# A change to a kernel

A Trainium2 kernel in raw Bass. Each change is traced through the code before it is run; then its result is given, and at the end why.

## The inputs

From the reference program:

~~~python
kernel_name = 'mk_adaln_attn_ffn_d1_seqx_r8_1b65b6'
~~~

The reference program's inputs, by name, type and shape:

~~~text
x: float32 [4, 256, 128]
cond_1024: float32 [4, 128]
L0_cond_w_q: float32 [128, 128]
L0_cond_b_q: float32 [128]
L0_cond_w_k: float32 [128, 128]
L0_cond_b_k: float32 [128]
L0_cond_w_v: float32 [128, 128]
L0_cond_b_v: float32 [128]
L0_cond_w_o: float32 [128, 128]
L0_cond_b_o: float32 [128]
L0_cond_w_f1: float32 [128, 512]
L0_cond_b_f1: float32 [512]
L0_cond_w_f2: float32 [512, 128]
L0_cond_b_f2: float32 [128]
L0_cond_w_ada: float32 [128, 768]
L0_cond_b_ada: float32 [768]
L0_attn_W_dq: float32 [128, 32]
L0_attn_W_uq: float32 [32, 128]
L0_attn_W_dkv: float32 [128, 32]
L0_attn_W_uk: float32 [32, 128]
L0_attn_W_uv: float32 [32, 128]
L0_attn_W_o: float32 [128, 128]
L0_cond2_Wx: float32 [128, 512]
L0_cond2_Wh: float32 [128, 512]
L0_cond2_b: float32 [512]
L0_ffn_w1: float32 [128, 512]
L0_ffn_b1: float32 [512]
L0_ffn_w2: float32 [512, 128]
L0_ffn_b2: float32 [128]
~~~

## The kernel

This version passes the check below. Parts that the changes do not touch are left out, as marked.

~~~python
import math
from contextlib import ExitStack
import concourse.bass as bass
from concourse import mybir
ALU = mybir.AluOpType
ACT = mybir.ActivationFunctionType
AX = mybir.AxisListType
F32 = mybir.dt.float32
F16 = mybir.dt.float16
BF16 = mybir.dt.bfloat16
B, S, D, H = 4, 256, 128, 16
HD = D // H
FF = 512
P = 128
HALVES = S // P
TILES = B * HALVES
GROUP = 4
NG = H // GROUP
FC = FF // P
# ... lines 20 to 34 left out
SLOTS = 4
(X_SQ, ARG, IS_SMALL, LN_MINUS, LN_PLUS, N_SQ, ALPHA, V_FACTOR, NORM_SQ, U_NORM,
 XY, TANH_N, Y_FACTOR, Y_SQ, X_WEIGHT, U_WEIGHT, DENOM, F1_FACTOR, ROOT, NEWTON, GUARDED) = range(21)
# ... lines 38 to 45 stand in the diff
BIAS_ROWS = BF16_PARTS * 4
def adaln_attention_lstm_ffn(nc, x, cond, w_q, b_q, w_k, b_k, w_v, b_v, w_o, b_o, w_f1, b_f1, w_f2, b_f2,
                             w_ada, b_ada, W_dq, W_uq, W_dkv, W_uk, W_uv, W_o, Wx, Wh, b_g, w1, b1, w2, b2, out):
    with ExitStack() as ctx:
        def sb(name, shape, dt=F32):
            return ctx.enter_context(nc.sbuf_tensor(name, shape, dt))
        def ps(name, shape, dt=F32):
            return ctx.enter_context(nc.psum_tensor(name, shape, dt))
        def sem(name):
            return ctx.enter_context(nc.semaphore(name))
        ident = sb("ident", [P, P])
        identb = sb("identb", [P, P], BF16)
        identh = sb("identh", [P, P], F16)
        mask = sb("mask", [P, GROUP, P], BF16)
# ... lines 60 to 72 left out
        wf2 = sb("wf2", [P, FC, D])
# ... lines 74 to 76 left out
        w_mla = sb("w_mla", [P, 3, D])
        wo_m = sb("wo_m", [P, D])
        wx = sb("wx", [P, 4, D])
# ... lines 80 to 89 stand in the diff
        b2s = sb("b2s", [1, D])
        x_tb = sb("x_tb", [P, CHUNKS, D])
        x_tm = sb("x_tm", [P, TILES, D])
# ... lines 93 to 102 left out
        qz = sb("qz", [P, H, B * S])
        pairs = qz[:].rearrange("p h n -> p (h n)").bitcast(F16)
        kS, qS = (pairs[:, i * NG * B * S:(i + 1) * NG * B * S].rearrange("p (g n) -> p g n", g=NG) for i in range(2))
        k_pair, q_pair = (pairs[:, i * TILES * H * SLOTS * HD:(i + 1) * TILES * H * SLOTS * HD].rearrange(
            "p (t h s d) -> p (t h) s d", t=TILES, s=SLOTS, d=HD) for i in range(2, 4))
        q_slab = pairs[:, H * B * S:].rearrange("p (h n) -> p h n", h=H)
        vaug = sb("vaug", [P, TILES, H, VP])
        hn = sb("hn", [P, 3, TILES, H])
        p_mla = sb("p_mla", [P, 2, 512])
        p_cond = [a[:].rearrange("p a t h d -> p a (t h d)")[:, i, :] for a in (q_sq, q_tm) for i in range(3)]
        oTs = sb("oTs", [P, 2, S])
        rd = sb("rd", [P, 2, HALVES, GROUP])
        rdm = sb("rdm", [P, 2, GROUP])
# ... lines 116 to 121 left out
        mx = sb("mx", [P, 2, GROUP])
        pt_mla = q_sq[:].rearrange("p a t h d -> p (a t h d)")[:, 1024:2048].rearrange("p (a n) -> p a n", a=2)
        q_tm_flat = q_tm[:].rearrange("p a t h d -> p (a t h d)")
# ... lines 125 to 136 stand in the diff
        o_sb = tb[:, 0:2, :]
        xT = x1_tm[:].rearrange("p t n -> p (t n)")
        oT = qT[:].rearrange("p t n -> p (t n)")
        bank = ps("bank", [P, 8, 512])
# ... lines 141 to 211 left out
        mx_ready = sem("mx_ready")
        mp_ready = sem("mp_ready")
        mt_mm = sem("mt_mm")
        mt_ready = sem("mt_ready")
        mpv_mm = sem("mpv_mm")
        mo_copied = sem("mo_copied")
        mo_turned = sem("mo_turned")
        mo_normed = sem("mo_normed")
        moT_mm = sem("moT_mm")
        moT_ready = sem("moT_ready")
# ... lines 222 to 225 left out
        wox_mm = sem("wox_mm")
        wox_ready = sem("wox_ready")
        x_turned = sem("x_turned")
# ... lines 229 to 241 stand in the diff
        y_ready = sem("y_ready")
        stored = [sem("stored_even"), sem("stored_odd")]
        block = ctx.enter_context(nc.Block())
        qk_f = q_tm[:].rearrange("p a t h d -> p (a t h) d")
        def doubled(a):
            return a.unsqueeze(2).to_broadcast([P, TILES * H, 2, HD])
        x_tiles = x.rearrange("b (h p) d -> p (b h) d", p=P)
        x_steps = x.rearrange("b (c t) d -> b t c d", t=STEPS)
        out_steps = out.rearrange("b (c t) d -> c t b d", t=STEPS)
# ... lines 251 to 259 left out
        UNITS += [(1, g, b, i) for g in range(NG) for b in range(B) for i in range(2)]
        GROUPS = [(half, g, b) for half in range(HALVES) for g in range(NG) for b in range(B)]
# ... lines 262 to 272 stand in the diff
        LAST = len(PIECES) - 1
# ... lines 274 to 279 stand in the diff
            return g if g < FIRST_UNITS else FIRST_UNITS + 2 * (g - FIRST_UNITS) + 1
        def blocks(m):
            half, g, b, i = UNITS[m]
            if half == 0:
                return [(GROUP * g + j, j, 0) for j in range(GROUP)]
            return [(GROUP * g + 2 * i + j, 2 * i + j, kc) for j in range(2) for kc in range(2)]
# ... lines 286 to 288 left out
        def _(sp):
# ... lines 290 to 310 left out
            for w_s, w_d in ((wx, Wx), (wh, Wh)):
                src = w_d.rearrange("k (g n) -> k g n", g=4)
                sp.dma_start(w_s[:, 0, :], src[:, 2, :]).then_inc(ld_rnn, 16)
                sp.dma_start(w_s[:, 1:3, :], src[:, 0:2, :]).then_inc(ld_rnn, 16)
                sp.dma_start(w_s[:, 3, :], src[:, 3, :]).then_inc(ld_rnn, 16)
# ... lines 316 to 319 left out
            sp.dma_start(w1s[:], w1).then_inc(ld_rnn, 16)
            sp.dma_start(b1s[:], column(b1, FC), allow_slow_non_contiguous=True).then_inc(ld_rnn, 16)
            sp.dma_start(w2s[:], w2.rearrange("(c p) d -> p c d", p=P)).then_inc(ld_rnn, 16)
            sp.dma_start(b2s[:], row(b2)).then_inc(ld_rnn, 16)
            for bb in range(B):
                sp.dma_start(x_tb[bb:P:B, :, :], x_steps[bb]).then_inc(ld_xtb, 16)
            sp.wait_ge(zeros, 2)
            for g in range(NG):
                sp.wait_ge(qT_ready, g + 1)
                for j in range(GROUP):
                    rows = slice(SLOTS * HD * j, SLOTS * HD * (j + 1))
                    sp.dma_start(q_slab[rows, GROUP * g + j, :], qS[rows, g, :]).then_inc(slab_group[g], 16)
            sp.wait_ge(bias_part, 2 * BF16_PARTS - 1)
            sp.dma_start(bg_rows[:], bg_parts).then_inc(bias_ready, 16)
            sp.wait_ge(zeros, 3)
            sp.wait_ge(mq_ready, 2)
            for h in range(H):
                sp.dma_start(qz[h * HD:(h + 1) * HD, h, :], flat(qT[h * HD:(h + 1) * HD])).then_inc(qz_group[h // GROUP], 16)
            for p, (c, a, z) in enumerate(PIECES):
                sp.wait_ge(y_ready, p + 1)
                sp.dma_start(out_steps[c, a // B:z // B], o_sb[a:z, c % 2, :]).then_inc(stored[c % 2], 16)
# ... lines 341 to 343 left out
        def _(pool):
            nc.gpsimd.memset(ident[:], 0.0).then_inc(consts, 1)
            nc.gpsimd.memset(mask[:], 0.0).then_inc(consts, 1)
            nc.gpsimd.memset(gate_cols[:], 0.0).then_inc(consts, 1)
            nc.gpsimd.memset(ones[:], 1.0).then_inc(consts, 1)
            pool.wait_ge(consts, 4)
            nc.gpsimd.affine_select(out=ident[:], in_=ident[:], compare_op=ALU.not_equal, fill=1.0, base=0,
                                    pattern=[[-1, P]], channel_multiplier=1).then_inc(consts, 1)
            nc.gpsimd.affine_select(out=mask[:], in_=mask[:], compare_op=ALU.is_ge, fill=MASKED, base=0,
                                    pattern=[[0, GROUP], [-1, P]], channel_multiplier=1).then_inc(consts, 1)
            pool.wait_ge(consts, 5)
            nc.gpsimd.tensor_copy(identb[:], ident[:]).then_inc(consts, 1)
            nc.gpsimd.tensor_copy(identh[:], ident[:]).then_inc(consts, 1)
            nc.gpsimd.memset(vaug[:], 0.0).then_inc(vaug_zero, 1)
            pool.wait_ge(vaug_zero, 1)
            nc.gpsimd.memset(vaug[:, :, :, HD:HD + 1], HEADS_UP).then_inc(zeros, 1)
            for h in range(H):
# ... lines 361 to 367 stand in the diff
            nc.gpsimd.memset(qz[:], 0.0).then_inc(zeros, 1)
            pool.wait_ge(pv_mm, B * NG)
            nc.gpsimd.memset(vaug[:, :, :, HD:HD + 1], 1.0).then_inc(zeros, 1)
            pool.wait_ge(w_ready, 4)
            bias = bg[:].rearrange("a g n -> a (g n)")
            for i in range(BF16_PARTS):
                part = bg_parts[:, 4 * i:4 * i + 4, :].rearrange("a g n -> a (g n)")
                nc.gpsimd.tensor_copy(part, bias).then_inc(bias_part, 1)
                pool.wait_ge(bias_part, 2 * i + 1)
# ... lines 377 to 383 stand in the diff
            act.dma_start(x_tm[:], x_tiles).then_inc(ld_x, 16)
            taken = [0, 0, 0]
            def col(k):
                return small[:, k, :]
            def root(a, y):
# ... lines 389 to 393 left out
                nc.scalar.activation(y, y, ACT.Exp, scale=-0.5).then_inc(roots_out, 1)
            def squared(src):
                for k in range(2):
                    taken[2] += 1
                    act.wait_ge(sq_in, taken[2])
                    ts = slice(TILES // 2 * k, TILES // 2 * (k + 1))
                    nc.scalar.activation(flat(tb[:, ts]), flat(src[:, ts]), ACT.Square).then_inc(sq_out, 1)
            def front_roots(k):
                root(col(ARG), col(ROOT))
                act.wait_ge(ratio_ready, k)
                nc.scalar.activation(col(LN_PLUS), col(ARG), ACT.Ln, bias=1.0)
                nc.scalar.activation(col(LN_MINUS), col(ARG), ACT.Ln, bias=1.0, scale=-1.0).then_inc(ln_ready, 1)
                root(col(ARG), col(ROOT))
            def join_roots(k):
# ... lines 408 to 413 left out
                nc.scalar.activation(col(TANH_N), col(U_NORM), ACT.Tanh).then_inc(tanh_out, 1)
            nc.scalar.preload_act_table_set(LN_EXP)
            for k, (a, z) in enumerate(ADA_PARTS):
                n = z - a
                for i in range(B * n // 512):
                    act.wait_ge(ada_mm, B // 2 * k + i + 1)
                    per = 512 // n
# ... lines 421 to 439 left out
            for g in range(NG):
                act.wait_ge(q_turned, g + 1)
                nc.scalar.activation(qS[:, g, :], bank[:, NG + g, :].bitcast(F16), ACT.Copy).then_inc(qT_ready, 1)
            for w in range(2 * B * NG):
# ... lines 444 to 447 left out
                nc.scalar.activation(p_cond[w % 6], bank[:, 2 * pair:2 * pair + 2, :].rearrange("p k n -> p (k n)"),
                                     ACT.Exp, scale=SCALE / QK_SCALE ** 2).then_inc(exp_done, 1)
# ... lines 450 to 459 left out
            for w in (wx, bg):
                for g0, g1, f in ((0, 3, .5), (3, 4, 1.)):
                    nc.scalar.mul(w[:, g0:g1, :], w[:, g0:g1, :], A_SCALE * f).then_inc(w_ready, 1)
            for g0, g1, f in ((0, 3, .5), (3, 4, 1.)):
# ... lines 464 to 469 stand in the diff
            squared(v_tm)
            root(col(GUARDED), col(V_FACTOR))
# ... lines 472 to 482 left out
            nc.scalar.activation(wox[:].rearrange("p g n -> p (g n)"), bank[:, 5, :], ACT.Copy).then_inc(wox_ready, 1)
# ... lines 484 to 486 left out
            for k in range(2):
                act.wait_ge(mq_mm, k + 1)
                nc.scalar.mul(flat(qT[:, 4 * k:4 * k + 4, :]), bank[:, 2 + k, :], SCALE).then_inc(mq_ready, 1)
# ... lines 490 to 504 stand in the diff
                    act.wait_ge(mpv_mm, m - 1)
                nc.scalar.activation(pt_mla[:, m % 2, :], bank[:, 2 + m % 2, :], ACT.Copy).then_inc(mt_ready, 1)
            for m in range(FIRST_UNITS):
                m_exp(m)
# ... lines 509 to 538 stand in the diff
        @block.vector
        def _(vec):
            counts = {}
            def go(ins, signal=None):
                s = dve if signal is None else signal
                ins.then_inc(s, 1)
                counts[id(s)] = counts.get(id(s), 0) + 1
                return s
            def done(s=dve):
                vec.wait_ge(s, counts[id(s)])
            def step(ins, signal=None):
                done(go(ins, signal))
            V = nc.vector
            def wide(a):
                return a.unsqueeze(2).to_broadcast([P, TILES, D])
            def statistics(src):
                for t in range(TILES):
                    go(V.bn_stats(st6[:, t, :], src[:, t, :]))
                done()
                for t in range(TILES):
                    go(V.bn_aggr(mv[:, t, :], st6[:, t, :]))
                done()
# ... lines 561 to 563 left out
            step(V.tensor_scalar(ada_b[:, D:2 * D], ada_b[:, D:2 * D], 1.0, None, ALU.add))
# ... lines 565 to 665 left out
            for t in range(TILES):
                vec.wait_ge(qkv_mm, t + 1)
                V.scalar_tensor_tensor(q_tm[:, :, t].rearrange("p a h d -> p a (h d)"),
                                       bank[:, 2 + t % 4, 0:3 * D].rearrange("p (a n) -> p a n", a=3), small[:, V_FACTOR, t:t + 1],
                                       bqkv[:], ALU.mult, ALU.add).then_inc(qkv_ready, 1)
# ... lines 671 to 685 left out
            for a in (0, 1):
                V.scalar_tensor_tensor(q_f[:, a * n:a * n + n, :], q_f[:, a * n:a * n + n, :], QK_SCALE,
                                       hn_g[:, a * n:a * n + n].unsqueeze(2).to_broadcast([P, n, HD]), ALU.mult, ALU.mult).then_inc(qk_scaled, 1)
            vec.wait_ge(zeros, 1)
            V.tensor_tensor(vaug[:].rearrange("p t h v -> p (t h) v")[:, :, 0:HD], q_f[:, 2 * n:3 * n, :],
                            hn_g[:, 2 * n:3 * n].unsqueeze(2).to_broadcast([P, TILES * H, HD]), ALU.mult).then_inc(vaug_ready, 1)
            vec.wait_ge(qk_scaled, 2)
            vec.wait_ge(q_high, 1)
            V.tensor_tensor(q_pair[:, :, 2:SLOTS, :], doubled(q_f[:, 0:n, :]), q_pair[:, :, 0:2, :], ALU.subtract).then_inc(q_low, 1)
            vec.wait_ge(k_high, 1)
            V.tensor_tensor(k_pair[:, :, 1:SLOTS:2, :], doubled(q_f[:, n:2 * n, :]), k_pair[:, :, 0:SLOTS:2, :], ALU.subtract).then_inc(k_low, 1)
            for g in range(NG):
                vec.wait_ge(k_turned, g + 1)
                V.tensor_copy(kS[:, g, :], bank[:, g, :].bitcast(F16)).then_inc(kT_ready, 1)
            def o_copy(u):
# ... lines 701 to 703 left out
                V.tensor_copy(oTs[:, u % 2, :], bank[:, 4 + u % 2, 0:S]).then_inc(o_copied, 1)
            def o_norm(u):
                vec.wait_ge(o_turned, u + 1)
                g, bb = divmod(u, B)
                tr = bank[:, 6 + u % 2, 0:S].rearrange("p (h j v) -> p h j v", h=HALVES, j=GROUP)
                step(V.reciprocal(rd[:, u % 2], tr[:, :, :, HD]))
                o4 = o_tm[:].rearrange("p t (g j d) -> p t g j d", g=NG, d=HD)
                V.tensor_tensor(o4[:, HALVES * bb:HALVES * bb + HALVES, g], tr[:, :, :, 0:HD],
                                rd[:, u % 2].unsqueeze(3).to_broadcast([P, HALVES, GROUP, HD]), ALU.mult).then_inc(o_normed, 1)
# ... lines 713 to 733 left out
            for t in range(TILES):
# ... lines 735 to 738 left out
                V.tensor_tensor(f1_tm[t % 2], bank[:, 2 + t % 2, :], bf1_all[:], ALU.add).then_inc(f1_biased, 1)
# ... lines 740 to 747 left out
            for t in range(TILES):
                go(V.scalar_tensor_tensor(ta[:, t, :], bank[:, 6 + t // 4, (t % 4) * P:(t % 4 + 1) * P], small[:, F1_FACTOR, t:t + 1], bf2[:], ALU.mult, ALU.add),
# ... lines 750 to 757 left out
            def m_max(m):
# ... lines 759 to 761 left out
                if m >= 2:
                    vec.wait_ge(mp_ready, m - 1)
                V.tensor_reduce(mx[:, m % 2, 0:512 // n], bank[:, m % 2, :].rearrange("p (j n) -> p j n", n=n), AX.X, ALU.max,
                                negate=True).then_inc(mx_ready, 1)
            def m_weights(m):
# ... lines 767 to 773 stand in the diff
                    vec.wait_ge(mo_turned, g - 1)
                V.tensor_copy(oTs[:, g % 2, 0:P], bank[:, 4, 0:P]).then_inc(mo_copied, 1)
# ... lines 776 to 782 stand in the diff
                                rdm[:, g % 2].unsqueeze(2).to_broadcast([P, GROUP, HD]), ALU.mult).then_inc(mo_normed, 1)
            def m_oT(half):
                vec.wait_ge(moT_mm, half + 1)
                for a, z in ((0, STEPS), (STEPS, P)):
                    V.tensor_copy(oT[:, half * 512 + a * B:half * 512 + z * B].rearrange("p (t b) -> p t b", b=B),
                                  bank[:, 0, :].rearrange("p (b t) -> p t b", b=B)[:, a:z, :]).then_inc(moT_ready, 1)
            m_max(0)
            for m in range(FIRST_UNITS):
                if m + 1 < FIRST_UNITS:
# ... lines 792 to 794 left out
                if m >= 2:
                    m_norm(m - 2)
# ... lines 797 to 803 stand in the diff
                vec.wait_ge(y_mm, p + 1)
# ... lines 805 to 811 stand in the diff
                    yield lambda: m_max(FIRST_UNITS + m)
                if w == 0 and 2 <= m <= SECOND_UNITS + 1:
                    yield lambda: m_weights(FIRST_UNITS + m - 2)
                if w == 1 and m >= 4 and m % 2 == 0 and m <= SECOND_UNITS + 2:
                    yield lambda: m_out(FIRST_UNITS + (m - 4) // 2)
                if w == 1 and m >= 5 and m % 2 == 1 and m <= SECOND_UNITS + 3:
                    yield lambda: m_norm(FIRST_UNITS + (m - 5) // 2)
# ... lines 819 to 839 stand in the diff
        @block.tensor
        def _(pe):
            T = nc.tensor
            pe.wait_ge(consts, 5)
            pe.wait_ge(ld_ada, 48)
            T.transpose(bank[:, 0, 0:B], cond4[:], ident[0:B, 0:B]).then_inc(cond_t, 1)
            pe.wait_ge(cond_ready, 2)
            for k, (a, z) in enumerate(ADA_PARTS):
                per = 512 // (z - a)
                for bb in range(B):
                    y = bank[:, 1 + 2 * k + bb // per, bb % per * (z - a):(bb % per + 1) * (z - a)]
                    T.matmul(y, ones[:], ada_b[:, a:z], start=True, stop=False)
                    ins = T.matmul(y, condR[:, bb], ada_w[:, a:z], start=False, stop=True)
                    if bb % per == per - 1:
                        ins.then_inc(ada_mm, 1)
            def turn8(src, base, signal, ready=None, count=0):
                for k in range(2):
                    if ready is not None:
                        pe.wait_ge(ready, count + k + 1)
                    for t in range(4):
                        ins = T.transpose(bank[:, base + k, t * P:(t + 1) * P], src(4 * k + t), ident[:])
# ... lines 861 to 863 left out
            for t in range(TILES):
# ... lines 865 to 867 left out
                T.matmul(bank[:, 2 + t % 4, 0:3 * D], vT[:, t, :], wqkv[:].rearrange("p a n -> p (a n)"), start=True, stop=True).then_inc(qkv_mm, 1)
# ... lines 869 to 876 left out
            def scores(w):
# ... lines 878 to 881 left out
                if w % (2 * B) == 0:
                    pe.wait_ge(slab_group[g], 16 * GROUP)
# ... lines 884 to 939 left out
            T.transpose(bank[0:64, 4, 0:P], wd[:].rearrange("p a n -> p (a n)"), ident[:]).then_inc(wd_turned, 1)
# ... lines 941 to 946 left out
            def f1_product(t):
                if t >= 2:
                    pe.wait_ge(f1_biased, t - 1)
                T.matmul(bank[:, 2 + t % 2, :], vT[:, t, :], wf1[:], start=True, stop=True).then_inc(f1_mm, 1)
# ... lines 951 to 972 left out
            T.transpose(bank[:, 4, 0:P], wo_m[:], ident[:]).then_inc(wo_turned, 1)
            pe.wait_ge(woT_ready, 1)
            T.matmul(bank[:, 5, :], woT, wx[:].rearrange("p g n -> p (g n)"), start=True, stop=True).then_inc(wox_mm, 1)
            turn8(lambda t: v_tm[:, t, :], 0, co_turned, cond_out)
            pe.wait_ge(w_mla_ready, 2)
            for j, signal in ((0, mq_mm), (1, mk_mm)):
                for k in range(2):
                    pe.wait_ge(co_ready, k + 1)
                    T.matmul(bank[:, 2 + 2 * j + k, :], w_mla[:, j, :], flat(vT[:, 4 * k:4 * k + 4, :]), start=True, stop=True).then_inc(signal, 1)
            for k in range(2):
                for t in range(4):
                    ins = T.matmul(bank[:, 6 + k, t * P:(t + 1) * P], vT[:, 4 * k + t, :], w_mla[:, 2, :], start=True, stop=True)
                ins.then_inc(mv_mm, 1)
            kT_flat = flat(kT[:])
            def m_scores(m, part=None):
                half, g, b, i = UNITS[m]
                n = P * (half + 1)
                per = 512 // n
                if m == FIRST_UNITS and part == 0:
                    pe.wait_ge(moT_ready, 2)
                if part in (None, 0) and m >= 2:
                    pe.wait_ge(mp_ready, m - 1)
                js = range(per) if part is None else [part]
                for j in js:
                    h = GROUP * g + 2 * i + j
                    T.matmul(bank[:, m % 2, j * n:(j + 1) * n], qz[:, h, b * S + half * P:b * S + half * P + P],
                             kT_flat[:, b * S:b * S + n], start=(j == 0), stop=True, skip_group_check=True)
                    if half == 1:
                        ins = T.matmul(bank[:, m % 2, (j + 1) * n - P:(j + 1) * n], identb[:], mask[:, 0, :], start=False, stop=True,
                                       skip_group_check=True)
                if half == 0:
                    ins = T.matmul(bank[:, m % 2, :], identb[:], mask[:], start=False, stop=True, skip_group_check=True)
                if js[-1] == per - 1:
                    ins.then_inc(ms_mm, 1)
            def m_turn(m, blocks=range(4)):
# ... lines 1008 to 1016 stand in the diff
                half, _, b, _ = UNITS[m]
                g = group_of(m)
                if parts[0] == 0:
# ... lines 1020 to 1025 stand in the diff
                                   start=(kc == 0), stop=(kc == half), tile_position=(0, VP * j))
                if parts[-1] == 3:
                    ins.then_inc(mpv_mm, 1)
            def m_back(g):
# ... lines 1030 to 1054 stand in the diff
                for t in range(4):
                    ins = T.transpose(bank[:, k, t * P:(t + 1) * P], x_tb[:, 4 * k + t, :], ident[:])
                ins.then_inc(x_turned, 1)
            pe.wait_ge(mv_ready, 1)
# ... lines 1059 to 1065 stand in the diff
            m_scores(0)
            for m in range(FIRST_UNITS):
                if m + 1 < FIRST_UNITS:
                    if (m + 1) % B == 0:
                        pe.wait_ge(qz_group[(m + 1) // B], 16 * GROUP)
                    m_scores(m + 1)
                if m >= 1:
                    m_values(m - 1)
                m_turn(m)
                if m >= 2:
# ... lines 1076 to 1086 stand in the diff
                    pe.wait_ge(hist_ready, STEPS * c + z // B)
# ... lines 1088 to 1158 stand in the diff
        'L0_cond2_Wx', 'L0_cond2_Wh', 'L0_cond2_b', 'L0_ffn_w1', 'L0_ffn_b1', 'L0_ffn_w2', 'L0_ffn_b2']
def kernel(**inputs):
    import numpy as np
# ... lines 1162 to 1169 left out
    args.append(nc.dram_tensor("out_y", (B, S, D), F32, kind="ExternalOutput").ap())
# ... lines 1171 to 1173 left out
~~~

## The check

Each version is built for the chip and then run in the instruction-level simulator with its race detector on. The run must end, and the outputs must be finite and agree with the reference within bounds. A version can fail by a data race, a semaphore race, a deadlock, NaN or inf, wrong values, a read of memory that it has not written, or a refusal by the build. The simulator fills memory that was never written with NaN and refuses most reads of bytes that still belong to an earlier tile.

## Change 1, to the kernel above

~~~diff
--- before.py
+++ after.py
@@ -38,8 +38,9 @@
 SMALL_COLS = 21
 STEPS = 32
 CHUNKS = S // STEPS
-GW = 4 * B
-H_SCALE = 4096.0
+H_SCALE = 2.0
+ROUNDER = 1.5 * 2.0 ** 13
+SMALLEST = 1e-20
 W_SCALE = 16.0
 A_SCALE = H_SCALE * W_SCALE
 BF16_PARTS = 3
@@ -80,10 +81,11 @@
         wh = sb("wh", [P, 4, D])
         bg = sb("bg", [1, 4, D])
         bg_rows = sb("bg_rows", [BIAS_ROWS, D], BF16)
-        gate_cols = sb("gate_cols", [BIAS_ROWS, STEPS * GW], BF16)
+        gate_cols = sb("gate_cols", [BIAS_ROWS, STEPS, 4, B], BF16)
         wox = sb("wox", [P, 4, D])
         wha = sb("wha", [P, 4, D], F16)
         whb = sb("whb", [P, 4, D], F16)
+        whn = sb("whn", [P, 4, D], F16)
         w1s = sb("w1s", [P, FF])
         b1s = sb("b1s", [P, FC])
         w2s = sb("w2s", [P, FC, D])
@@ -125,12 +127,14 @@
         wdT = q_tm_flat[0:64, 0:P]
         woT = q_tm_flat[:, 0:P]
         bg_parts = p_mla[0:1].rearrange("p a n -> p (a n)").bitcast(BF16)[:, 0:BIAS_ROWS * D].rearrange("p (r n) -> p r n", n=D)
-        gates = sb("gates", [P, 2, 5 * B])
-        so = sb("so", [P, 2, B])
-        pr = sb("pr", [P, 2, 2 * B])
-        th = sb("th", [P, 2, B])
-        ha = sb("ha", [P, 2, B], F16)
-        hb = sb("hb", [P, 2, B], F16)
+        keep = sb("keep", [P, 2, B])
+        emit = sb("emit", [P, 2, B])
+        cell_f = sb("cell_f", [P, 2, B, 4])
+        cell_a = sb("cell_a", [P, 2, B, 4])
+        cell = sb("cell", [P, 2, B, 4])
+        hid_f = sb("hid_f", [P, 2, B, 5])
+        hid_a = sb("hid_a", [P, 2, B, 5])
+        hid = sb("hid", [P, 2, B, 5], F16)
         h0 = sb("h0", [P, B])
         hist = v_tm[:].rearrange("p t n -> p (t n)").rearrange("p (t b) -> p t b", b=B)
         gel = ta[:].rearrange("p (a f) n -> p a f n", a=2)
@@ -229,13 +233,18 @@
         xT_ready = sem("xT_ready")
         w_ready = sem("w_ready")
         h_ready = sem("h_ready")
-        hb_ready = sem("hb_ready")
         hist_ready = sem("hist_ready")
-        gates_mm = sem("gates_mm")
-        gates_act = sem("gates_act")
+        keep_mm = sem("keep_mm")
+        emit_mm = sem("emit_mm")
+        new_mm = sem("new_mm")
+        keep_act = sem("keep_act")
+        emit_act = sem("emit_act")
+        new_act = sem("new_act")
+        kept = sem("kept")
         c_new = sem("c_new")
         th_act = sem("th_act")
-        p_ready = sem("p_ready")
+        sig_ready = sem("sig_ready")
+        inv_ready = sem("inv_ready")
         ff_mm = sem("ff_mm")
         gel_ready = sem("gel_ready")
         y_mm = sem("y_mm")
@@ -262,11 +271,11 @@
         FIRST_UNITS = B * NG
         SECOND_UNITS = 2 * B * NG
         ADA_PARTS = ((0, 2 * D), (2 * D, 6 * D))
-        INPUTS_AT = {STEPS - 4: (0, 3), STEPS - 3: (3, 6), STEPS - 2: (6, 9)}
-        free_steps = [t for t in range(S) if t % STEPS not in INPUTS_AT]
-        slot_of = {t: divmod(i, 3) for i, t in enumerate(free_steps)}
+        INPUT_PARTS = 11
+        INPUTS_FROM = 17
+        slot_of = {t: divmod(t, 3) for t in range(3 * (SECOND_UNITS + 4))}
         NO_SLOT = (S, 0)
-        TAIL_FROM = free_steps[3 * (SECOND_UNITS + 3) + 2]
+        TAIL_FROM = 3 * (SECOND_UNITS + 3) + 2
         FFN_FROM = S // 2
         FFN_EVERY = 16
         PIECES = [(c, 0, P) for c in range(CHUNKS - 1)] + [(CHUNKS - 1, 0, P - VP), (CHUNKS - 1, P - VP, P)]
@@ -274,6 +283,26 @@
         FFN_STEPS = [FFN_FROM + FFN_EVERY * c for c in range(CHUNKS - 1)] + [S - VP // B]
         ffn_of = {t0 + i: (p, i) for p, t0 in enumerate(FFN_STEPS) for i in range(min(FFN_EVERY, S - t0))}
         NO_PIECE = (LAST, S)
+        UP_AT = ({i: range(i, i + 1) for i in range(FC)}, {i: range(2 * i, 2 * i + 2) for i in range(2)})
+        GELU_AT = ({i + FC: range(i, i + 1) for i in range(FC)}, {2: range(FC)})
+        DOWN_AT = ({i + 4: range(i, i + 1) for i in range(FC + 2)}, {2: range(0, 2), 3: range(2, 4), 4: range(4, 6)})
+        RESULT_AT = (11, 7)
+        def squeezed(p):
+            return int(p == LAST - 1)
+        def keep_bank(c):
+            return bank[:, 3 + c // 4, (c % 4) * P:(c % 4 + 1) * P].rearrange("p (t b) -> p t b", b=B)
+        def emit_bank(c):
+            return bank[:, 5 - c // 4 * 4, (c % 4) * P:(c % 4 + 1) * P].rearrange("p (t b) -> p t b", b=B)
+        def new_bank(c):
+            return bank[:, 6 + c // 2 % 2, (c % 2) * 2 * P:(c % 2 + 1) * 2 * P].rearrange("p (t g b) -> p t g b", g=2, b=B)
+        def turn_bank(m):
+            return 2 + m % 2 if m < FIRST_UNITS else 2
+        def back_bank(g):
+            return bank[:, 5, 0:P] if g < FIRST_UNITS else bank[:, 4, P:2 * P]
+        def up_bank(c):
+            return bank[:, c % 2 * 3, :]
+        def down_bank(c):
+            return bank[:, 2, c % 2 * D:(c % 2 + 1) * D]
         def group_of(m):
             return m if m < FIRST_UNITS else FIRST_UNITS + (m - FIRST_UNITS) // 2
         def last_unit(g):
@@ -361,7 +390,8 @@
                 ins = nc.gpsimd.memset(q_slab[:, h, :], 0.0)
             ins.then_inc(zeros, 1)
             for i in range(BF16_PARTS):
-                nc.gpsimd.affine_select(out=gate_cols[:], in_=gate_cols[:], compare_op=ALU.not_equal, fill=1.0, base=-4 * i,
+                cols = gate_cols[:].rearrange("r t g b -> r (t g b)")
+                nc.gpsimd.affine_select(out=cols, in_=cols, compare_op=ALU.not_equal, fill=1.0, base=-4 * i,
                                         pattern=[[0, STEPS], [-1, 4], [0, B]], channel_multiplier=1).then_inc(consts, 1)
                 pool.wait_ge(consts, 9 + i)
             pool.wait_ge(score_mm, 2 * B * NG)
@@ -377,7 +407,7 @@
                 if i < BF16_PARTS - 1:
                     nc.gpsimd.tensor_tensor(bias, bias, part, ALU.subtract).then_inc(bias_part, 1)
                     pool.wait_ge(bias_part, 2 * i + 2)
-            pool.wait_ge(w_ready, 7)
+            pool.wait_ge(w_ready, 8)
             nc.gpsimd.tensor_tensor(whb[:], wh[:], wha[:], ALU.subtract).then_inc(w_ready, 1)
         @block.scalar
         def _(act):
@@ -464,6 +494,7 @@
                 nc.scalar.mul(wh[:, g0:g1, :], wh[:, g0:g1, :], W_SCALE * f).then_inc(w_ready, 1)
             act.wait_ge(w_ready, 6)
             nc.scalar.activation(wha[:].rearrange("p g n -> p (g n)"), wh[:].rearrange("p g n -> p (g n)"), ACT.Copy).then_inc(w_ready, 1)
+            nc.scalar.mul(whn[:].rearrange("p g n -> p (g n)"), wh[:].rearrange("p g n -> p (g n)"), -1.0).then_inc(w_ready, 1)
             nc.scalar.mul(h0[:], condT[:], H_SCALE).then_inc(w_ready, 1)
             nc.scalar.preload_act_table_set(LN_EXP)
             front_roots(2)
@@ -490,15 +521,19 @@
             for k in range(2):
                 act.wait_ge(x_turned, k + 1)
                 nc.scalar.activation(xT[:, 512 * k:512 * k + 512], bank[:, k, :], ACT.Copy).then_inc(xT_ready, 1)
-            def m_exp(m):
-                act.wait_ge(mx_ready, m + 1)
-                if m >= 2:
-                    act.wait_ge(mt_mm, m - 1)
+            def m_exp(m, part=None):
                 n = P * (UNITS[m][0] + 1)
-                for j in range(512 // n):
+                per = 512 // n
+                js = range(per) if part is None else [part]
+                if js[0] == 0:
+                    act.wait_ge(mx_ready, m + 1)
+                    if m >= 2:
+                        act.wait_ge(mt_mm, m - 1)
+                for j in js:
                     ins = nc.scalar.activation(p_mla[:, m % 2, j * n:(j + 1) * n], bank[:, m % 2, j * n:(j + 1) * n],
                                                ACT.Exp, bias=mx[:, m % 2, j:j + 1])
-                ins.then_inc(mp_ready, 1)
+                if js[-1] == per - 1:
+                    ins.then_inc(mp_ready, 1)
             def m_weights(m):
                 act.wait_ge(mt_mm, m + 1)
                 if m >= 2:
@@ -509,30 +544,37 @@
                 if m:
                     m_weights(m - 1)
             m_weights(FIRST_UNITS - 1)
-            def gelu(p):
+            def gelu(p, fs=range(FC)):
                 c, a, z = PIECES[p]
-                act.wait_ge(ff_mm, p + 1)
-                if 2 <= p < LAST:
-                    act.wait_ge(y_mm, p - 1)
-                for f in range(FC):
-                    nc.scalar.activation(gel[:, c % 2, f, a:z], bank[:, c % 2, f * P + a:f * P + z], ACT.Gelu,
-                                         scale=1.0 / H_SCALE, bias=b1s[:, f:f + 1]).then_inc(gel_ready, 1)
+                if fs[0] == 0:
+                    act.wait_ge(ff_mm, p + 1)
+                    if 2 <= p < LAST:
+                        act.wait_ge(y_mm, p - 1)
+                for f in fs:
+                    nc.scalar.activation(gel[:, c % 2, f, a:z], up_bank(c)[:, f * P + a:f * P + z], ACT.Gelu,
+                                         scale=-1.0 / H_SCALE, bias=b1s[:, f:f + 1]).then_inc(gel_ready, 1)
             def act_jobs(t):
                 m, w = slot_of.get(t, NO_SLOT)
-                if w == 0 and 1 <= m <= SECOND_UNITS:
-                    yield lambda: m_exp(FIRST_UNITS + m - 1)
+                if w in (0, 1) and 1 <= m <= SECOND_UNITS:
+                    yield lambda: m_exp(FIRST_UNITS + m - 1, w)
                 p, i = ffn_of.get(t, NO_PIECE)
-                if i == 2:
-                    yield lambda: gelu(p)
+                if i in GELU_AT[squeezed(p)]:
+                    yield lambda: gelu(p, GELU_AT[squeezed(p)][i])
             for t in range(S):
                 k = t % 2
-                src = bank[:, 6 + (t // STEPS) % 2, (t % STEPS) * GW:(t % STEPS + 1) * GW]
+                c, i = divmod(t, STEPS)
                 if t == 0:
                     act.wait_ge(c_new, 1)
-                act.wait_ge(gates_mm, t + 1)
-                nc.scalar.activation(gates[:, k, 0:GW], src, ACT.Tanh, scale=1.0 / A_SCALE).then_inc(gates_act, 1)
+                act.wait_ge(keep_mm, t + 1)
+                nc.scalar.activation(keep[:, k, :], keep_bank(c)[:, i], ACT.Tanh, scale=1.0 / A_SCALE).then_inc(keep_act, 1)
+                act.wait_ge(emit_mm, t + 1)
+                nc.scalar.activation(emit[:, k, :], emit_bank(c)[:, i], ACT.Tanh, scale=1.0 / A_SCALE).then_inc(emit_act, 1)
+                act.wait_ge(new_mm, t + 1)
+                nc.scalar.activation(cell_f[:, k, :, 1:3].rearrange("p b s -> p s b"), new_bank(c)[:, i], ACT.Tanh,
+                                     scale=1.0 / A_SCALE).then_inc(new_act, 1)
                 act.wait_ge(c_new, t + 2)
-                nc.scalar.activation(th[:, k, :], gates[:, 1 - k, 4 * B:5 * B], ACT.Tanh, scale=0.5).then_inc(th_act, 1)
+                nc.scalar.activation(hid_a[:, k, :, 0:4:3], cell[:, k, :, 3].unsqueeze(2).to_broadcast([P, B, 2]), ACT.Tanh,
+                                     scale=-1.0).then_inc(th_act, 1)
                 for job in act_jobs(t):
                     job()
             gelu(LAST)
@@ -767,7 +809,7 @@
                 vec.wait_ge(mt_mm, m + 1)
                 if m >= 2:
                     vec.wait_ge(mpv_mm, m - 1)
-                V.tensor_copy(pt_mla[:, m % 2, :], bank[:, 2 + m % 2, :]).then_inc(mt_ready, 1)
+                V.tensor_copy(pt_mla[:, m % 2, :], bank[:, turn_bank(m), :]).then_inc(mt_ready, 1)
             def m_out(g):
                 vec.wait_ge(mpv_mm, last_unit(g) + 1)
                 if g >= 2:
@@ -776,7 +818,7 @@
             def m_norm(g):
                 half, hg, b = GROUPS[g]
                 vec.wait_ge(mo_turned, g + 1)
-                tr = bank[:, 5, 0:P].rearrange("p (j v) -> p j v", j=GROUP)
+                tr = back_bank(g).rearrange("p (j v) -> p j v", j=GROUP)
                 step(V.reciprocal(rdm[:, g % 2], tr[:, :, HD]))
                 o4 = o_tm[:].rearrange("p t (g j d) -> p t g j d", g=NG, d=HD)
                 V.tensor_tensor(o4[:, HALVES * b + half, hg], tr[:, :, 0:HD],
@@ -797,7 +839,15 @@
             m_out(FIRST_UNITS - 1)
             m_norm(FIRST_UNITS - 2)
             m_norm(FIRST_UNITS - 1)
-            step(V.memset(gates[:], 0.0), c_new)
+            for tile in (cell_f, cell_a, cell, hid_f, hid_a):
+                go(V.memset(tile[:], 0.0))
+            done()
+            go(V.memset(cell_f[:, :, :, 3], 0.5))
+            go(V.memset(cell_a[:, :, :, 0:2], 1.0))
+            go(V.memset(hid_f[:, :, :, 2], -1.0))
+            go(V.memset(hid_a[:, :, :, 1:3], ROUNDER))
+            done()
+            step(V.memset(keep[:], 0.0), c_new)
             m_oT(0)
             def result(p):
                 c, a, z = PIECES[p]
@@ -805,7 +855,7 @@
                 vec.wait_ge(ld_xtb, 64)
                 if 2 <= p < LAST:
                     vec.wait_ge(stored[c % 2], 16 * (c // 2))
-                V.tensor_tensor(o_sb[a:z, c % 2, :], bank[a:z, 2 + c % 2, 0:D], x_tb[a:z, c, :], ALU.add).then_inc(y_ready, 1)
+                V.tensor_tensor(o_sb[a:z, c % 2, :], down_bank(c)[a:z], x_tb[a:z, c, :], ALU.add).then_inc(y_ready, 1)
             def vec_jobs(t):
                 m, w = slot_of.get(t, NO_SLOT)
                 if w == 2 and m < SECOND_UNITS:
@@ -819,21 +869,26 @@
                 if t == TAIL_FROM + 1:
                     yield lambda: m_oT(1)
                 p, i = ffn_of.get(t, NO_PIECE)
-                if i == 7:
+                if i == RESULT_AT[squeezed(p)]:
                     yield lambda: result(p)
             for t in range(S):
                 k = t % 2
-                vec.wait_ge(gates_act, t + 1)
-                V.scalar_tensor_tensor(pr[:, k, :], gates[:, k, B:3 * B], 1.0, gates[:, k, 3 * B:5 * B], ALU.add, ALU.mult).then_inc(p_ready, 1)
-                V.tensor_scalar(so[:, k, :], gates[:, k, 0:B], 1.0, 0.5 * H_SCALE, ALU.add, ALU.mult)
-                vec.wait_ge(p_ready, t + 1)
-                V.scalar_tensor_tensor(gates[:, 1 - k, 4 * B:5 * B], pr[:, k, B:2 * B], 0.5, pr[:, k, 0:B], ALU.mult, ALU.add).then_inc(c_new, 1)
+                vec.wait_ge(keep_act, t + 1)
+                V.scalar_tensor_tensor(cell_a[:, k, :, 2], keep[:, k, :], 1.0, cell[:, 1 - k, :, 3], ALU.add, ALU.mult).then_inc(kept, 1)
+                vec.wait_ge(emit_act, t + 1)
+                V.tensor_scalar(hid_f[:, k, :, 1:5:3], emit[:, k, :].unsqueeze(2).to_broadcast([P, B, 2]), 1.0, SMALLEST,
+                                ALU.add, ALU.max).then_inc(sig_ready, 1)
+                vec.wait_ge(new_act, t + 1)
+                vec.wait_ge(kept, t + 1)
+                V.tensor_tensor_scan(cell[:, k].rearrange("p b s -> p (b s)"), cell_f[:, k].rearrange("p b s -> p (b s)"),
+                                     cell_a[:, k].rearrange("p b s -> p (b s)"), 0.0, ALU.mult, ALU.add).then_inc(c_new, 1)
+                vec.wait_ge(sig_ready, t + 1)
+                V.reciprocal(hid_f[:, k, :, 3], hid_f[:, k, :, 1]).then_inc(inv_ready, 1)
                 vec.wait_ge(th_act, t + 1)
-                V.tensor_tensor(ha[:, k, :], so[:, k, :], th[:, k, :], ALU.mult).then_inc(h_ready, 1)
-                hs = hist[:, t, :]
-                V.tensor_tensor(hs, so[:, k, :], th[:, k, :], ALU.mult).then_inc(hist_ready, 1)
-                vec.wait_ge(hist_ready, t + 1)
-                V.tensor_tensor(hb[:, k, :], hs, ha[:, k, :], ALU.subtract).then_inc(hb_ready, 1)
+                vec.wait_ge(inv_ready, t + 1)
+                V.tensor_tensor_scan(hid[:, k].rearrange("p b s -> p (b s)"), hid_f[:, k].rearrange("p b s -> p (b s)"),
+                                     hid_a[:, k].rearrange("p b s -> p (b s)"), 0.0, ALU.mult, ALU.add).then_inc(h_ready, 1)
+                V.tensor_tensor(hist[:, t, :], hid_f[:, k, :, 1], hid_a[:, k, :, 0], ALU.mult).then_inc(hist_ready, 1)
                 for job in vec_jobs(t):
                     job()
             result(LAST)
@@ -1008,9 +1063,9 @@
                 if blocks[0] == 0:
                     pe.wait_ge(mp_ready, m + 1)
                     if m >= 2:
-                        pe.wait_ge(mt_ready, m - 1)
+                        pe.wait_ge(mt_ready, m - 1 if m < FIRST_UNITS else m)
                 for i in blocks:
-                    ins = T.transpose(bank[:, 2 + m % 2, i * P:(i + 1) * P], p_mla[:, m % 2, i * P:(i + 1) * P], ident[:])
+                    ins = T.transpose(bank[:, turn_bank(m), i * P:(i + 1) * P], p_mla[:, m % 2, i * P:(i + 1) * P], ident[:])
                 if blocks[-1] == 3:
                     ins.then_inc(mt_mm, 1)
             def m_values(m, parts=range(4)):
@@ -1020,6 +1075,8 @@
                     pe.wait_ge(mt_ready, m + 1)
                     if g >= 1:
                         pe.wait_ge(mo_copied, g)
+                    if g >= FIRST_UNITS:
+                        pe.wait_ge(mo_normed, g - 1 + (m - FIRST_UNITS) % 2)
                 for i in parts:
                     h, j, kc = blocks(m)[i]
                     ins = T.matmul(bank[VP * j:VP * j + VP, 4, 0:P], vaug[:, HALVES * b + kc, h, :], pt_mla[:, m % 2, i * P:(i + 1) * P],
@@ -1030,25 +1087,33 @@
                 pe.wait_ge(mo_copied, g + 1)
                 if g >= 1:
                     pe.wait_ge(mo_normed, g)
-                T.transpose(bank[:, 5, 0:P], oTs[:, g % 2, 0:P], ident[:]).then_inc(mo_turned, 1)
+                T.transpose(back_bank(g), oTs[:, g % 2, 0:P], ident[:]).then_inc(mo_turned, 1)
             def m_turn_out(half):
                 pe.wait_ge(mo_normed, (half + 1) * FIRST_UNITS)
                 for b in range(B):
                     ins = T.transpose(bank[:, 0, b * P:(b + 1) * P], o_tm[:, HALVES * b + half, :], ident[:])
                 ins.then_inc(moT_mm, 1)
-            def inputs_of(c, parts):
-                acc = bank[:, 6 + c % 2, :]
-                by_gate = acc.rearrange("p (t g b) -> p t g b", g=4, b=B)
-                cols = slice(c * P, (c + 1) * P)
-                for i in parts:
-                    if i == 0:
-                        T.matmul(acc, bg_rows[:], gate_cols[:], start=True, stop=True, skip_group_check=True)
-                    elif i <= 4:
-                        T.matmul(by_gate[:, :, i - 1, :], wx[:, i - 1, :], xT[:, cols], start=False, stop=True, skip_group_check=True)
-                    else:
-                        if i == 5 and c in (0, 1, 4):
-                            pe.wait_ge(moT_ready, (1, 2, None, None, 4)[c])
-                        T.matmul(by_gate[:, :, i - 5, :], wox[:, i - 5, :], oT[:, cols], start=False, stop=True, skip_group_check=True)
+            gate_outs = (emit_bank, lambda c: new_bank(c)[:, :, 0, :], keep_bank, lambda c: new_bank(c)[:, :, 1, :])
+            def bias_of(c, gates):
+                if gates == "keep":
+                    T.matmul(keep_bank(c), bg_rows[:], gate_cols[:, :, 2, :], start=(c % 4 == 0), stop=True, skip_group_check=True)
+                elif gates == "emit":
+                    T.matmul(emit_bank(c), bg_rows[:], gate_cols[:, :, 0, :], start=(c % 4 == 0), stop=True, skip_group_check=True)
+                else:
+                    T.matmul(new_bank(c), bg_rows[:], gate_cols[:, :, 1:4:2, :], start=(c % 2 == 0), stop=True, skip_group_check=True)
+            def input_of(c, gate):
+                T.matmul(gate_outs[gate](c), wx[:, gate, :], xT[:, c * P:(c + 1) * P], start=False, stop=True, skip_group_check=True)
+            def attended_of(c, gate):
+                T.matmul(gate_outs[gate](c), wox[:, gate, :], oT[:, c * P:(c + 1) * P], start=False, stop=True, skip_group_check=True)
+            def inputs_of(c, i):
+                if i < 3:
+                    bias_of(c, ("keep", "emit", "new")[i])
+                elif i < 7:
+                    input_of(c, i - 3)
+                else:
+                    if i == 7 and c in (1, 4):
+                        pe.wait_ge(moT_ready, 2 if c == 1 else 4)
+                    attended_of(c, i - 7)
             pe.wait_ge(ld_xtb, 64)
             for k in range(2):
                 pe.wait_ge(co_ready, k + 1)
@@ -1059,7 +1124,9 @@
             pe.wait_ge(bias_ready, 16)
             pe.wait_ge(consts, 11)
             pe.wait_ge(xT_ready, 2)
-            inputs_of(0, range(0, 5))
+            bias_of(0, "new")
+            for gate in (1, 3):
+                input_of(0, gate)
             pe.wait_ge(mk_ready, 2)
             pe.wait_ge(qz_group[0], 16 * GROUP)
             pe.wait_ge(zeros, 4)
@@ -1076,11 +1143,17 @@
                     m_back(m - 2)
             m_values(FIRST_UNITS - 1)
             m_back(FIRST_UNITS - 2)
+            bias_of(0, "keep")
+            input_of(0, 2)
             m_back(FIRST_UNITS - 1)
             m_turn_out(0)
+            bias_of(0, "emit")
+            input_of(0, 0)
             pe.wait_ge(wox_ready, 1)
-            inputs_of(0, range(5, 9))
-            pe.wait_ge(w_ready, 9)
+            pe.wait_ge(moT_ready, 1)
+            for gate in range(4):
+                attended_of(0, gate)
+            pe.wait_ge(w_ready, 10)
             def ffn_up(p, fs=range(FC)):
                 c, a, z = PIECES[p]
                 if fs[0] == 0:
@@ -1088,71 +1161,73 @@
                     if p >= 2:
                         pe.wait_ge(gel_ready, FC * (p if p == LAST else p - 1))
                 for f in fs:
-                    ins = T.matmul(bank[:, c % 2, f * P + a:f * P + z], w1s[:, f * P:(f + 1) * P],
+                    ins = T.matmul(up_bank(c)[:, f * P + a:f * P + z], w1s[:, f * P:(f + 1) * P],
                                    hist[:, c * STEPS + a // B:c * STEPS + z // B, :].rearrange("p t b -> p (t b)"), start=True, stop=True)
                 if fs[-1] == FC - 1:
                     ins.then_inc(ff_mm, 1)
             def ffn_down(p, parts):
                 c, a, z = PIECES[p]
-                y = bank[a:z, 2 + c % 2, 0:D]
+                y = down_bank(c)[a:z]
                 at = dict(tile_position=(0, a)) if z - a <= VP else {}
                 for i in parts:
                     if i == 0:
-                        if 2 <= p < LAST:
-                            pe.wait_ge(y_ready, p - 1)
+                        if 1 <= p < LAST:
+                            pe.wait_ge(y_ready, p)
                         T.matmul(y, ones[:, a:z], b2s[:], start=True, stop=False, **at)
+                    elif i == 1:
                         T.matmul(y, oT[:, c * P + a:c * P + z], wo_m[:], start=False, stop=False, **at)
                     else:
-                        pe.wait_ge(gel_ready, FC * p + i)
-                        ins = T.matmul(y, gel[:, c % 2, i - 1, a:z], w2s[:, i - 1, :], start=False, stop=(i == FC), **at)
-                if parts[-1] == FC:
+                        pe.wait_ge(gel_ready, FC * p + i - 1)
+                        ins = T.matmul(y, gel[:, c % 2, i - 2, a:z], w2s[:, i - 2, :], start=False, stop=(i == FC + 1), **at)
+                if parts[-1] == FC + 1:
                     ins.then_inc(y_mm, 1)
             def pe_jobs(t):
                 m, w = slot_of.get(t, NO_SLOT)
-                if w == 0 and 3 <= m <= SECOND_UNITS + 2:
-                    yield lambda: m_values(FIRST_UNITS + m - 3, range(3, 4))
-                if w == 0 and m < SECOND_UNITS:
-                    yield lambda: m_scores(FIRST_UNITS + m, 0)
-                if w == 0 and m >= 5 and m % 2 == 1 and m <= SECOND_UNITS + 3:
-                    yield lambda: m_back(FIRST_UNITS + (m - 5) // 2)
-                if w == 1 and m < SECOND_UNITS:
-                    yield lambda: m_scores(FIRST_UNITS + m, 1)
-                if w == 1 and 1 <= m <= SECOND_UNITS:
-                    yield lambda: m_turn(FIRST_UNITS + m - 1, range(0, 1))
+                if w in (0, 1) and m < SECOND_UNITS:
+                    yield lambda: m_scores(FIRST_UNITS + m, w)
+                if w == 1 and 2 <= m <= SECOND_UNITS + 1:
+                    yield lambda: m_values(FIRST_UNITS + m - 2, range(0, 2))
                 if w == 2 and 1 <= m <= SECOND_UNITS:
-                    yield lambda: m_turn(FIRST_UNITS + m - 1, range(1, 4))
+                    yield lambda: m_turn(FIRST_UNITS + m - 1)
                 if w == 2 and 2 <= m <= SECOND_UNITS + 1:
-                    yield lambda: m_values(FIRST_UNITS + m - 2, range(0, 3))
+                    yield lambda: m_values(FIRST_UNITS + m - 2, range(2, 4))
+                if w == 2 and m >= 4 and m % 2 == 0 and m <= SECOND_UNITS + 2:
+                    yield lambda: m_back(FIRST_UNITS + (m - 4) // 2)
                 if t == TAIL_FROM:
                     yield lambda: m_turn_out(1)
-                if t % STEPS in INPUTS_AT and t < S - STEPS:
-                    yield lambda: inputs_of(t // STEPS + 1, range(*INPUTS_AT[t % STEPS]))
                 p, i = ffn_of.get(t, NO_PIECE)
-                if i in (0, 1):
-                    yield lambda: ffn_up(p, range(2 * i, 2 * i + 2))
-                if i in (2, 3, 4):
-                    yield lambda: ffn_down(p, (range(0, 1), range(1, 3), range(3, 5))[i - 2])
+                if i in UP_AT[squeezed(p)]:
+                    yield lambda: ffn_up(p, UP_AT[squeezed(p)][i])
+                if i in DOWN_AT[squeezed(p)]:
+                    yield lambda: ffn_down(p, DOWN_AT[squeezed(p)][i])
+                i = t % STEPS - INPUTS_FROM
+                if 0 <= i < INPUT_PARTS and t < S - STEPS:
+                    yield lambda: pe.wait_ge(new_act, t + 1)
+                    yield lambda: inputs_of(t // STEPS + 1, i)
+            keep_gate, emit_gate, new_gates = range(2, 3), range(0, 1), range(1, 4, 2)
             for t in range(S):
                 k = (t + 1) % 2
-                acc = bank[:, 6 + (t // STEPS) % 2, (t % STEPS) * GW:(t % STEPS + 1) * GW]
+                c, i = divmod(t, STEPS)
                 if t:
                     pe.wait_ge(h_ready, t)
-                def add(w, h):
-                    for g in range(4):
-                        ins = T.matmul(acc[:, g * B:(g + 1) * B], w[:, g, :], h, start=False, stop=True, skip_group_check=True)
+                def add(gates):
+                    for gate in gates:
+                        acc = gate_outs[gate](c)[:, i]
+                        if t == 0:
+                            ins = T.matmul(acc, wh[:, gate, :], h0[:], start=False, stop=True, skip_group_check=True)
+                        else:
+                            T.matmul(acc, wha[:, gate, :], hid[:, k, :, 2], start=False, stop=True, skip_group_check=True)
+                            T.matmul(acc, whb[:, gate, :], hid[:, k, :, 2], start=False, stop=True, skip_group_check=True)
+                            ins = T.matmul(acc, whn[:, gate, :], hid[:, k, :, 4], start=False, stop=True, skip_group_check=True)
                     return ins
-                if t == 0:
-                    add(wh, h0[:]).then_inc(gates_mm, 1)
-                else:
-                    add(wha, ha[:, k, :])
-                    add(whb, ha[:, k, :])
-                    pe.wait_ge(hb_ready, t)
-                    add(wha, hb[:, k, :]).then_inc(gates_mm, 1)
+                add(keep_gate).then_inc(keep_mm, 1)
+                add(emit_gate).then_inc(emit_mm, 1)
+                add(new_gates).then_inc(new_mm, 1)
                 for job in pe_jobs(t):
                     job()
-            ffn_down(LAST, range(0, 1))
+            ffn_down(LAST, range(0, 2))
             ffn_up(LAST)
-            ffn_down(LAST, range(1, FC + 1))
+            ffn_down(LAST, range(2, FC + 2))
 _INS = ['x', 'cond_1024', 'L0_cond_w_q', 'L0_cond_b_q', 'L0_cond_w_k', 'L0_cond_b_k', 'L0_cond_w_v', 'L0_cond_b_v',
         'L0_cond_w_o', 'L0_cond_b_o', 'L0_cond_w_f1', 'L0_cond_b_f1', 'L0_cond_w_f2', 'L0_cond_b_f2', 'L0_cond_w_ada',
         'L0_cond_b_ada', 'L0_attn_W_dq', 'L0_attn_W_uq', 'L0_attn_W_dkv', 'L0_attn_W_uk', 'L0_attn_W_uv', 'L0_attn_W_o',
~~~

### Trace

1. Hunks in order.
 - Constants: `GW` goes, `H_SCALE` 4096 to 2, new `ROUNDER`, `SMALLEST`.
 - SBUF: `gate_cols` reshaped; `whn` added; `gates/so/pr/th/ha/hb` replaced by `keep/emit/cell*/hid*`.
 - Semaphores: `keep/emit/new_mm`, `*_act`, `kept`, `sig_ready`, `inv_ready`.
 - Schedule: `slot_of`, `INPUTS_FROM`, `UP_AT/GELU_AT/DOWN_AT`, bank helpers (keep 3/4, emit 5/1, new 6/7, turn 2, back 4, up 0/3, down 2).
 - Pool: affine view, wait of 8.
 - Scalar: `whn`, split `m_exp`, split `gelu`, step body.
 - Vector: turn and back banks, memsets, `result`, two scans.
 - Tensor: `m_turn`, `m_values`, `m_back`, inputs, FFN, recurrence.

2. `w_ready`. Scaling `wx` and `bg` gives 4, `wh` gives 6, `wha` 7, `whn` 8, `h0` 9. Pool waits 8 and adds the tenth; PE waits 10. All nine Scalar increments come from one queue, which the Trainium skill's PSUM page calls strict FIFO. The counts agree. `whn` reads `wh` after `act.wait_ge(w_ready, 6)`.

3. Cell arithmetic. The load puts source block 2 in gate 0, blocks 0 and 1 in gates 1 and 2, block 3 in gate 3. The removed code multiplied (gate1+1) by gate3 and (gate2+1) by the cell. The scan is flat over b,s with state = f·state + a:
 - slot 0: 0·s + 1 = 1.
 - slot 1: tanh(gate1) + 1.
 - slot 2: (1+i)·g + `cell_a` slot 2, which is (1+keep)·c.
 - slot 3: half of that, the true cell.
 `cell_f` slot 0 is zero, so nothing leaks between batches. The view `1:3`, rearranged `p s b`, puts gate 1 in slot 1 and gate 3 in slot 2, matching `gate_outs`.

4. Hidden scan. Let q = 1+emit and T = tanh(c).
 - slot 0: -T.
 - slot 1: -Tq + 12288. Between 2^13 and 2^14 the fp32 spacing is 2^-10, so this rounds.
 - slot 2: -s + 12288 = r, the rounded 2h. |r| ≤ 2 on a 2^-10 grid is exact in fp16.
 - slot 3: r/q - T.
 - slot 4: r - Tq, the negated residual.
 `whn` is -wh, so its product with slot 4 adds the residual. Can q = 0 make inf times 0? `ALU.max` with 1e-20 leaves a finite reciprocal, and r is 0 there. Slot 1 stores about 12288, inside fp16 range. This needs the running state not to be rounded to the fp16 output; the VectorE page gives FP32 internal compute but does not describe the scan. That is a residual doubt, as is a builder check on low-precision scan output.

5. Signs and scales. `hist` is q·(-T) = -2h, and `gelu` uses `scale=-1.0 / H_SCALE`. `h0` is 2·cond, and weights times state give A_SCALE = 32 in every term. They agree.

6. First writes. `cell_f`, `cell_a`, `cell`, `hid_f`, `hid_a` are memset, with `done()` before the overlaid constants. `keep` follows and raises `c_new` to 1, which Scalar awaits at t=0. `emit` is written by Scalar before its read. `hid` is not memset, but the scan writes all five slots and t=0 uses `h0`. No unwritten byte is read.

7. Step semaphores, t=0: keep_mm 1, keep_act 1, kept 1; emit_act 1, sig_ready 1; new_act 1; scan waits `kept, 1`; c_new 2; inv_ready 1; th_act 1; h_ready 1. PE at t=1 waits h_ready 1 and reads `hid[:, 0]`. At t=255 c_new reaches 257, and Scalar waits 257. Same-engine read-after-write: `kept`, `sig_ready`, `inv_ready` each have a wait before the reader. The previous cell is read after keep_act, whose chain passes c_new through th_act, h_ready and keep_mm.

8. Does the `hist` read of `hid_a[:, k]` at t race Scalar's rewrite at t+2? Scalar first waits c_new t+4, set by a Vector scan two steps behind `hist` in the strict FIFO. It closes. `hid_f` is rewritten at t+2 only after the wait for emit_act t+3, whose chain passes h_ready t+2, set behind `hist` of t, and `hid[k]` is rewritten at t+2 only after new_mm of t+2, behind PE's reads of step t+1.

9. Bank 3 at start. `bias_of(0, "keep")` clears bank 3 after `m_values(15)`, which waited mt_ready 16, so the copy out of bank 3 is over. Bank 5 is cleared after `m_turn_out(0)`, which waited mo_normed 16. From then on turns use bank 2 and backs use bank 4. No foreign start hits 3 or 5, so chunks 1 to 3 with start=False find clear bits and overwrite.

10. Later input banks. Chunk 4 biases begin at t=113: keep in bank 4, emit in bank 1 at 114, new in bank 6 at 115 while chunk 3 reads bank 7. Attention ends with `m_turn_out(1)` at t=107 after mo_normed 32, so banks 4 and 1 are free. Chunk 5 shares bank 6's second half, whose bits chunk 4 cleared. Chunk 6 starts bank 7 at t=179, while chunk 5 is in 6. Does an input matmul collide with Scalar reading the same bank for step t? `pe.wait_ge(new_act, t + 1)` comes first, and keep and emit reads precede it on Scalar. It closes.

11. Bank 4 now holds PV and the back transpose. Second group 0 (g=16) takes units 16 and 17. Unit 16 at slots m=2 waits mo_copied 16 and mo_normed 15; unit 17 waits mo_normed 16. At m=4, unit 18 (g=17) waits mo_copied 17, so the read by `m_out(16)` is over; then `m_back(16)` writes columns P:2P. At m=5, unit 19 waits mo_normed 17, set by `m_norm(16)` in the same step on Vector, which needs only mo_turned 17. There is neither a collision nor a cycle. Parts 2 and 3 have no wait, but Vector's next bank-4 read needs mo_turned or mpv_mm, both after them. Last trip: back at m=34 (t=104), norm at m=35 (t=106).

12. Bank 2 turns. `m_turn(16)` waits mt_ready 16; unit 17 waits 17, which Vector sets at w=0 of the slot whose w=2 turns it. Scores in bank m%2: `m_scores(M)` waits mp_ready M-1, and the split exp increments only on its last part. It closes.

13. FFN. p=0 at t=128: up at offsets 0 to 3, bank 0; gelu at 4 to 7; down parts at 4 to 9; result at 11. Down part 2 at offset 6 waits gel_ready 1, produced at 4. p=1 uses bank 3 at t=144; keep left bank 3 after t=127. Down of p waits y_ready p, so Vector has left bank 2. p=7 at 248 uses the squeezed tables; result at 255. For LAST, the down writes partitions 96 to 127 of bank 2 while Vector may read 0 to 95: other quadrants, which the skill's PSUM page says may be accessed together. `ffn_up(LAST)` waits gel_ready 32. Final ff_mm, y_mm and y_ready each reach 9.

14. Operands. Shapes match: `gate_cols[:, :, 1:4:2, :]` is 32×2×4, 256 columns, within one bank. `1:5:3` and `0:4:3` give two slots each. Semaphores grow by 5; SBUF grows by under 2 KiB. The unseen total is not formed.

15. Weighing: no printed line yields a race, cycle, bad bit or wrong sign. The riskiest new access is bank 4 shared between PV and back transpose, closed by `pe.wait_ge(mo_normed, g - 1 + (m - FIRST_UNITS) % 2)`. The remaining doubt is the scan with fp16 output. The forecast is a pass.

Verdict before the run: it passes the check (chance of passing: 77 in 100).

### Result

The version passed the check. It also gave the right result on a Trainium2 chip.

## Why change 1 passed

A near version failed with a data race:

~~~text
PsumBankConflict: PSUM bank conflict (core 0): Activation READ(bank) and the earlier PE WRITE(bank) both use PSUM bank 0, partitions 0-31, and nothing orders them: the earlier instruction is PE instruction #2692 and engine Activation is only synchronized with PE instructions through #2691.
Prior Instruction I-10778 :  PE Matmult out=[dt.float32@bank_set+128:[[4096, 128], [1, 128]]] in=[dt.float32@v_tm_set:[[1024, 128], [1, 128]], dt.float32@w1s_set+128:[[512, 128], [1, 128]]] start_tensor_calc=True stop_tensor_calc=True tile_size=(128, 128) tile_position=(0, 0)  update:S[ff_mm]++1
[cut]
~~~

From that version to this one:

~~~diff
--- before.py
+++ after.py
@@ -285,5 +285,5 @@
         NO_PIECE = (LAST, S)
         UP_AT = ({i: range(i, i + 1) for i in range(FC)}, {i: range(2 * i, 2 * i + 2) for i in range(2)})
-        GELU_AT = ({i + 1: range(i, i + 1) for i in range(FC)}, {2: range(FC)})
+        GELU_AT = ({i + FC: range(i, i + 1) for i in range(FC)}, {2: range(FC)})
         DOWN_AT = ({i + 4: range(i, i + 1) for i in range(FC + 2)}, {2: range(0, 2), 3: range(2, 4), 4: range(4, 6)})
         RESULT_AT = (11, 7)
@@ -547,8 +547,9 @@
             def gelu(p, fs=range(FC)):
                 c, a, z = PIECES[p]
-                if fs[0] == 0 and 2 <= p < LAST:
-                    act.wait_ge(y_mm, p - 1)
+                if fs[0] == 0:
+                    act.wait_ge(ff_mm, p + 1)
+                    if 2 <= p < LAST:
+                        act.wait_ge(y_mm, p - 1)
                 for f in fs:
-                    act.wait_ge(ff_mm, FC * p + f + 1)
                     nc.scalar.activation(gel[:, c % 2, f, a:z], up_bank(c)[:, f * P + a:f * P + z], ACT.Gelu,
                                          scale=-1.0 / H_SCALE, bias=b1s[:, f:f + 1]).then_inc(gel_ready, 1)
@@ -1161,6 +1162,8 @@
                         pe.wait_ge(gel_ready, FC * (p if p == LAST else p - 1))
                 for f in fs:
-                    T.matmul(up_bank(c)[:, f * P + a:f * P + z], w1s[:, f * P:(f + 1) * P],
-                             hist[:, c * STEPS + a // B:c * STEPS + z // B, :].rearrange("p t b -> p (t b)"), start=True, stop=True).then_inc(ff_mm, 1)
+                    ins = T.matmul(up_bank(c)[:, f * P + a:f * P + z], w1s[:, f * P:(f + 1) * P],
+                                   hist[:, c * STEPS + a // B:c * STEPS + z // B, :].rearrange("p t b -> p (t b)"), start=True, stop=True)
+                if fs[-1] == FC - 1:
+                    ins.then_inc(ff_mm, 1)
             def ffn_down(p, parts):
                 c, a, z = PIECES[p]
~~~

The easiest break was the feed-forward up product, newly spread over four steps. One piece's four column blocks share one PSUM bank, `up_bank(c)`. The Trainium skill's PSUM page says two engines must not use one bank and quadrant at once, even at different columns, so a finished column block is not enough for a reader.

In this version PE signals `ff_mm` only `if fs[-1] == FC - 1`, and `gelu` starts with `act.wait_ge(ff_mm, p + 1)`, so all four writes are complete before Scalar reads. `GELU_AT` starts at offset `FC` = 4, after the last up product at offset 3; for the squeezed piece it starts at 2, after the last up product at 1. The next write to that bank waits on `gel_ready`.

The near version signalled per block, waited `FC * p + f + 1`, and ran block f's gelu at offset f + 1, beside up block f + 1. The message's PE write, at `bank_set+128` with `w1s_set+128` and no offset in `v_tm_set`, is block 1 of piece 0. The unnamed Activation read is likely the gelu of block 0, one step after its product. Synchronization through #2691 fits that step's `new_mm` wait, likely. The rule comes from the PSUM page and the message.

The trace in hindsight. The forecast was right. Steps 9 to 13 carried it, but on this point step 13 gave only the up and gelu offsets and the final `ff_mm` count; it never asked whether Scalar could read one block while PE wrote another in the same bank, which is what failed nearby.

Step 9 is false as worded: "No foreign start hits 3 or 5". `ffn_up` writes bank 3 with `start=True` for odd chunks, from t=144 (step 13 says so itself). Chunks 1 to 3 of the keep gate are unaffected, since bank 3 is left after t=127.

The result settles the doubts of steps 4 and 14: the fp16-output scan is accepted and accurate enough in simulator and on the chip, and the unseen space total fits.

To carry over. When a PSUM-bank product is split across steps and its reader is split too, check that the reader's wait covers the last write to the bank, not only the block it reads, or that PE's later writes to the bank wait for the read.
